# A change to a kernel

A Trainium2 kernel in raw Bass. Each change is traced through the code before it is run; then its result is given, and at the end why.

## The inputs

From the reference program:

~~~python
kernel_name = 'mk_conv_preact_d4_conv_nchw16_r2_52a106'
~~~

The reference program's inputs, by name, type and shape:

~~~text
x: float32 [8, 16, 64, 64]
L0_conv_W: float32 [4, 4, 48, 48, 3, 3]
L0_conv_b: float32 [4, 4, 48]
L1_conv_weight: float32 [16, 16, 3, 3]
L2_conv_base_weight: float32 [16, 16, 9, 9]
L2_conv_spline_weight: float32 [16, 16, 9, 9, 8]
L2_conv_spline_scaler: float32 [16, 16, 9, 9]
L2_conv_bias_weight: float32 [16]
L3_conv_combinator: float32 [16, 144]
L3_conv_bias: float32 [16]
~~~

## The kernel

This version passes the check below. Parts that the changes do not touch are left out, as marked.

~~~python
from contextlib import ExitStack
import numpy as np
import concourse.bass as bass
from concourse import mybir
P = 128
C = 16
WD = 64
HT = 64
PIX = 512
B = 8
K3 = 3
NG = 3
KC = K3 * C
TAPS = 9
RAW_COLUMNS = KC * TAPS
ONE_COLUMNS = C * TAPS
TURN_ROWS = 66
TRIPLE = 3
HALO = 2 * C
# ... lines 20 to 33 left out
RX = 32
RW = RX + 1
TS = RQ * RW
# ... lines 37 to 40 left out
LEAD = 1 + TS
HALF = B // 2
PIECE = 2 * SEG
SLOTS_K = 4
SLOTS_F = 3
SLOTS_S = 3
SLOTS_O = 4
STORE_LAG = 4
SLOTS_1 = 3
SSLOT = 2 * SEG + 1
TOP = 1 + EVEN
EXT = TS + 2 * RW
# ... lines 53 to 55 left out
class Cell:
    def __init__(self, k, n_in, outs):
        self.k, self.n_in, self.outs = k, n_in, outs
        self.m = len(outs)
        self.kind = f"{n_in}{self.m}"
        self.pieces = 2 if self.kind == "33" else 1
# ... lines 62 to 65 left out
        self.halves = 2 if self.kind == "33" else 1
# ... lines 67 to 87 left out
def terms(kind, h, s):
    todo = []
    if kind == "33":
        own, rest = (-1, LEAD), (2 * LEAD - 1, 3 * LEAD)
        for dx in range(K3):
            at = shifted(own, s, dx)
            todo += [(0, at, P, dx * 96), (1, at, P, dx * 96), (0, at, P, 288 + dx * 96)]
    if kind == "13":
        rest = (h * HOFF - 1, SEG + h * HOFF)
    if kind in ("33", "13"):
        first = 576 if kind == "33" else 0
# ... lines 99 to 102 left out
    if kind in ("22", "21", "31"):
        n = 2 if kind == "22" else 3
# ... lines 105 to 108 left out
    if kind == "12":
# ... lines 110 to 113 left out
    if kind == "31":
# ... lines 115 to 119 left out
COPIES = {"33": [(1, 2 * LEAD, 2 * LEAD, 2 * LEAD), (0, 2 * LEAD, 3 * LEAD, LEAD - 1),
# ... lines 121 to 125 left out
COLUMNS = {"33": 4 * LEAD, "13": 2 * SEG, "12": PATCH, "22": PATCH, "21": PATCH, "31": 2 * PATCH}
OWN_COLUMNS = {"33": 2 * LEAD, "31": PATCH}
# ... lines 128 to 133 left out
def build(nc, x, l0w, l0b, l1w, l2base, l2spline, l2scale, l2bias, l3w, l3bias, consts, out):
# ... lines 135 to 140 left out
    for cell in cells:
# ... lines 142 to 145 left out
    LAT = nc.dram_tensor("lattice", (n_rows, 2 * SEG), F32, kind="Internal").ap()
    LATS = LAT.rearrange("x (s f) -> (x s) f", s=2)
    TP = {}
    for cell in cells:
        columns = 288 if cell.m == 3 else 512
        if cell.kind == "31":
            TP[cell.k] = [nc.dram_tensor(f"taps{cell.k}{g}", (2, 2, n, C, 2, columns), F32, kind="Internal").ap()
                          for g, n in (("a", 2), ("b", 1))]
        else:
            shape = (2, 4, cell.n_in, C, columns) if cell.m == 3 else (2, 2, cell.n_in, C, 2, columns)
            TP[cell.k] = [nc.dram_tensor(f"taps{cell.k}", shape, F32, kind="Internal").ap()]
    TPK = nc.dram_tensor("taps_kan", (2, 2, KC, FEATS * 4 * C), F32, kind="Internal").ap()
    pieces_before, chunks_before, stores_before = [0], [0], [0]
    for cell in cells:
        stores_before.append(stores_before[-1] + cell.stores)
        for b in range(B):
            pieces_before.append(pieces_before[-1] + cell.pieces)
            chunks_before.append(chunks_before[-1] + cell.chunks)
    TOTP, TOTCH = pieces_before[-1], chunks_before[-1]
    halves_before, copied_before, last_user, user = [0], [0], [], {}
    for s in range(STEPS):
        cell = cells[s // B]
        halves = [(halves_before[s] + i) % SLOTS_K for i in range(cell.halves)]
        last_user.append(max((user[q] for q in halves if q in user), default=None))
        user.update((q, s) for q in halves)
        halves_before.append(halves_before[s] + cell.halves)
        copied_before.append(copied_before[s] + (cell.pieces if COPIES[cell.kind] else 0))
    def piece_step(i):
        return max(s for s in range(STEPS) if pieces_before[s] <= i)
    def chunks_to(i):
        s = piece_step(i)
        return chunks_before[s] + cells[s // B].chunks * (i - pieces_before[s] + 1) // cells[s // B].pieces
# ... lines 178 to 200 left out
    with ctx:
        def sb(name, shape, dt=F32):
            return ctx.enter_context(nc.sbuf_tensor(name, shape, dt))
        def sem(name):
            return ctx.enter_context(nc.semaphore(name))
        X = sb("X", [P, B, PIX])
        S = sb("S", [P, SLOTS_K * PIECE + SLOTS_S * SSLOT])
        F = sb("F", [P, SLOTS_F * FSLOT], F32R)
        WA = sb("WA", [P, WA_SIZE], F32R)
        WX = sb("WX", [P, 8 * P + 1600], F32R)
        W3 = sb("W3", [P, 2, 4, P], F32R)
# ... lines 212 to 244 left out
        W1 = WX[:, 0:8 * P].rearrange("p (a t m) -> p a t m", a=2, m=P)
# ... lines 246 to 251 left out
        FZ = F[:, :].rearrange("p (s f) -> p s f", s=SLOTS_F)
        FP = FZ[:, :, 0:2 * PIECE].rearrange("p s (a f) -> p s a f", a=2)
        F1 = FZ[:, :, 2 * PATCH:FSLOT].rearrange("p s (a f) -> p s a f", a=2)
        F1_OWN, F1_HALO = F1[:, :, :, RW:RW + TS], F1[:, :, :, EXT:EXT + TS]
# ... lines 256 to 262 left out
        GROUP_TILES = (FR[:, 0:2], FL[:, 0:2])
# ... lines 264 to 277 left out
            return FL[:, 2] if g == 0 else FS
        def halo_tile(t):
            return halo_pair(t // 2)[:, t % 2] if t < PAIRS - 1 else FR[:, 2, 1]
        def l3_slot(b):
            return L3S[max(0, b - B + 3)]
        PB = [ctx.enter_context(nc.psum_tensor(f"PB{i}", [P, 512], F32)) for i in range(8)]
        OUT_BANK = PB[0:2]
        SPLINE_BANK = (PB[5], PB[6], PB[0])
        RING_BANK = PB[3:7]
        LAST_BANK = PB[3:5]
        BIAS_BANK = PB[0]
        STAT_BANK = (PB[7], PB[2])
        TR_BANK = PB[7]
        channel_loaded = [sem(f"channel_loaded{i}") for i in range(XPARTS)]
        x_loaded = [sem(f"x_loaded{i}") for i in range(2)]
        x_split, x_split_act = sem("x_split"), sem("x_split_act")
        idf_loaded, const_loaded, bias_loaded = sem("idf_loaded"), sem("const_loaded"), sem("bias_loaded")
        raw_loaded = [sem("raw_loaded0"), sem("raw_loaded1")]
        single_loaded = sem("single_loaded")
        raw_clear = sem("raw_clear")
        kan_loaded = sem("kan_loaded")
        kan_ready = sem("kan_ready")
        pool_step = sem("pool_step")
        pool_const = sem("pool_const")
        bias_rep = sem("bias_rep")
        bias_done = sem("bias_done")
        bias_ready = sem("bias_ready")
        st_clear, xn_clear = sem("st_clear"), sem("xn_clear")
        kr_clear = sem("kr_clear")
        wt_clear = sem("wt_clear")
        w2_clear = sem("w2_clear")
        wa_clear = sem("wa_clear")
        ns_clear = sem("ns_clear")
        ns3_clear = sem("ns3_clear")
        l3_clear = sem("l3_clear")
        image_stored = [sem(f"image_stored{b}") for b in range(B)]
        input_stored = [sem(f"input_stored{i}") for i in range(2)]
        image_loaded = [sem(f"image_loaded{q}") for q in range(SLOTS_K)]
        tp_stored = sem("tp_stored")
        w_loaded = [sem("w_loaded0"), sem("w_loaded1")]
        w0_loaded = sem("w0_loaded")
        w1_loaded, w2_loaded, w3_loaded = sem("w1_loaded"), sem("w2_loaded"), sem("w3_loaded")
        mv_ready = sem("mv_ready")
        group_ready = sem("group_ready")
        nv_ready = sem("nv_ready")
        pool_norm = sem("pool_norm")
        norm_ready = sem("norm_ready")
        xn_act, xn_dve = sem("xn_act"), sem("xn_dve")
# ... lines 326 to 331 stand in the diff
        added = [sem(f"added{blk}") for blk in range(3)]
        turned = sem("turned")
        turned_hi = sem("turned_hi")
        turned_lo = sem("turned_lo")
        l1_ns, l1_hi, l1_lo, l1_done = sem("l1_ns"), sem("l1_hi"), sem("l1_lo"), sem("l1_done")
        l1_halo = [sem(f"l1_halo{z}") for z in range(SLOTS_1)]
        l3_ns, l3_hi, l3_lo, l3_done = sem("l3_ns"), sem("l3_hi"), sem("l3_lo"), sem("l3_done")
        l3_halo = [sem(f"l3_halo{z}") for z in range(3)]
        k_ns = sem("k_ns")
        kan_u = sem("kan_u")
        kan_a2, kan_v2 = sem("kan_a2"), sem("kan_v2")
        near, far, feat_ready = sem("near"), sem("far"), sem("feat_ready")
        feat_hi, feat_lo = sem("feat_hi"), sem("feat_lo")
        tanh_ready, silu_ready = sem("tanh_ready"), sem("silu_ready")
        silu_hi, silu_lo = sem("silu_hi"), sem("silu_lo")
        edge_ready, edge_step, edge_done = sem("edge_ready"), sem("edge_step"), sem("edge_done")
        tile_used = sem("tile_used")
        halo_rows = [sem(f"halo_rows{r}") for r in range(KAN_SETS + 1)]
        out_staged = sem("out_staged")
        stored = [sem("stored0"), sem("stored1")]
        stored_pool = [sem("stored_pool0"), sem("stored_pool1")]
        block = ctx.enter_context(nc.Block())
        def dma_total(dmas):
            return 16 * len(list(dmas))
        def raw_slot(s):
            first = halves_before[s] % SLOTS_K * PIECE
            return flat[:, first:first + cells[s // B].halves * PIECE]
        def raw_view(s, h):
            cell, raw = cells[s // B], raw_slot(s)
            if cell.kind == "33":
                return raw.rearrange("p (t f) -> p t f", t=4)[:, :, h * HOFF:h * HOFF + LEAD]
            return raw[0:cell.in_rows, 0:COLUMNS[cell.kind]]
        def piece_view(s, h, part):
            cell, slot = cells[s // B], (pieces_before[s] + h) % SLOTS_F
            first = part * (PATCH if cell.kind == "21" else PIECE)
            to = FZ[0:cell.in_rows, slot, first:first + COLUMNS[cell.kind]]
            return to.rearrange("p (t f) -> p t f", t=4) if cell.kind == "33" else to
        def xn_rows(r, s, h):
            at = r * PIECE + s * (SEG + 1) + h * EVEN
            return wide(XN[:, at:at + TS])[:, :, 0:RX]
        def channel_rows(r, s, h):
            return XC.rearrange("p (q h r w s) -> p h r s q w", h=2, r=2, w=RX, s=2)[:, h, r, s]
        def row_halves(b, s):
            return OT[:, b % 2].rearrange("p y (w s) -> p s y w", s=2)[:, s]
        XN_ORDER = [(r, s, h) for r in range(2) for s in range(2) for h in range(2)]
        def staged(s):
            return ST[:, s % SLOTS_S]
        def target_row(p, b, o, r):
# ... lines 380 to 500 left out
        def cell_spread(cell):
            def to(rows, at, n, t=None):
# ... lines 503 to 506 left out
            if cell.m == 3:
                if cell.n_in == 3:
                    for part in range(2):
                        for g, rows in enumerate((low, high)):
                            yield to(rows, part * 288, 288), taps[part, :, g]
                at, g = (576, 2) if cell.n_in == 3 else (0, 0)
                for rows in (low, high):
                    yield to(rows, at, 288), taps[0, :, g]
                yield to(low, at + 288, 192), taps[1, :, g, :, 96:288]
                yield to(high, at + 288, 96), taps[1, :, g, :, 0:96]
            elif cell.kind == "22":
                for part in range(2):
                    src = taps[part].rearrange("r g c s (t f) -> (r g c s) t f", t=4)
                    for dy in range(2):
                        yield to(every, (part * 2 + dy) * 2 * P, 2 * P, 4), src[:, :, dy * 2 * HALO:(dy + 1) * 2 * HALO]
            elif cell.kind == "12":
                hi, lo = (taps[part].rearrange("r g c s (t f) -> (r g c s) t f", t=4) for part in range(2))
                for dy in range(2):
                    cols = slice(dy * 2 * HALO, (dy + 1) * 2 * HALO)
                    for rows in (low, high):
                        yield to(rows, dy * 2 * P, 2 * P, 4), hi[:, :, cols]
                    yield to(low, (4 + dy) * P, P, 2), lo[:, 0:2, cols]
                    yield to(high, (4 + dy) * P, P, 2), lo[:, 2:4, cols]
            else:
                for part in range(2):
                    src = taps[part].rearrange("r g c s (u f) -> (r g c s) u f", u=4)
                    for dy in range(3):
                        yield to(every, (part * 3 + dy) * 2 * P, 2 * P, 4), src[:, :, dy * HALO:dy * HALO + 4 * C]
                if cell.n_in == 3:
                    hi, lo = (TP[cell.k][1][part].rearrange("r g c s (u f) -> (r g c s) u f", u=4) for part in range(2))
                    for dy in range(3):
                        cols = slice(dy * HALO, dy * HALO + 4 * C)
                        for rows in (low, high):
                            yield to(rows, (12 + dy * 2) * P, 2 * P, 4), hi[:, :, cols]
                        yield to(low, (18 + dy) * P, P, 2), lo[:, 0:2, cols]
                        yield to(high, (18 + dy) * P, P, 2), lo[:, 2:4, cols]
        def single_spread(to):
            for part in range(2):
                src = WT[0:C, part, 0:720].bitcast(F32).rearrange("p (x f) -> p x f", x=5)
                for s in range(2):
                    blocks = [(s * 4 * C + y * C, 0, 4 - y) for y in range(4)]
                    blocks += [(side * HALO + s * C, 2, (5, 0)[side]) for side in range(2)]
                    for row, tile, first in blocks:
                        dst = to[row:row + C, part, tile:tile + 2, :].bitcast(F32)
# ... lines 551 to 594 left out
        def group_halos(g):
            for odd in range(2):
                own = GROUP_TILES[g][:, odd].rearrange("p t a f -> p (t a) f")
                halo = halo_pair(g)[odd * 4 * C:(odd + 1) * 4 * C].rearrange("p t a f -> p (t a) f")
                yield from image_halos(own, halo)
        def circular_halos(z):
            for side, y in enumerate((3, 0)):
                for s in range(2):
                    rows = slice(s * 4 * C + y * C, s * 4 * C + (y + 1) * C)
                    to = slice(side * HALO + s * C, side * HALO + (s + 1) * C)
                    yield (F1[to, z, :, EXT:EXT + TS].bitcast(F32),
                           F1[rows, z, :, 2 * RW * side:2 * RW * side + TS].bitcast(F32))
        def image_halos(own, halo):
            for side, y in enumerate((3, 0)):
                for s in range(2):
                    src = own[s * 4 * C + y * C:s * 4 * C + (y + 1) * C].bitcast(F32)
                    dst = halo[side * HALO + s * C:side * HALO + (s + 1) * C].bitcast(F32)
# ... lines 612 to 633 left out
        def _(sp):
# ... lines 635 to 647 left out
            def l1_halos(j):
                z = j % SLOTS_1
                sp.wait_ge(l1_lo, j + 1)
                for dst, src in circular_halos(z):
                    sp.dma_start(dst, src).then_inc(l1_halo[z], 16)
# ... lines 653 to 657 left out
            for s in range(STEPS):
# ... lines 659 to 662 left out
                if before is not None and COPIES[cells[before // B].kind]:
                    sp.wait_ge(raw_read, copied_before[before + 1])
                elif before is not None:
                    sp.wait_ge(lo_ready, pieces_before[before + 1])
# ... lines 667 to 681 left out
            def l3_halos(b):
                slot = l3_slot(b)
                sp.wait_ge(l3_lo, b + 1)
                for dst, src in image_halos(slot[:, 0], slot[:, 1]):
                    sp.dma_start(dst, src).then_inc(l3_halo[max(0, b - B + 3)], 16)
            for b in range(B):
# ... lines 688 to 690 left out
                for g in range(KAN_SETS):
                    if b:
                        sp.wait_ge(tile_used, used(b - 1, f"halo{g}"))
# ... lines 694 to 713 left out
        def _(pool):
# ... lines 715 to 735 left out
            def clear_taps(name):
                n = TURN_AT[name]
                before = TURNS[n - 2]
                if before in ("circular", "conv"):
                    loaded, to = (w1_loaded, W1) if before == "circular" else (w3_loaded, W3)
                    pool.wait_ge(loaded, dma_total(single_spread(to)))
# ... lines 742 to 754 left out
            def spread_single(name, b):
                to, loaded = (W1, w1_loaded) if name == "circular" else (W3, w3_loaded)
                if b == 0:
                    pool.wait_ge(turned_hi, TURN_AT[name])
                    pool.wait_ge(turned_lo, TURN_AT[name])
                dmas = list(single_spread(to))
                for dst, src in dmas[share(len(dmas), b, 3):share(len(dmas), b + 1, 3)]:
                    pool.dma_start(dst, src).then_inc(loaded, 16)
            o0 = 0
            o1 = o0 + NJ * 81 * BASES
            o2 = o1 + NJ * 81
            o3 = o2 + NJ * 81
            kan_flat = KS[:, :]
            assert o3 + FEATS * 9 * NJ <= 1782
            SPL = kan_flat[:, o0:o1].rearrange("o (j a n s) -> o j a n s", j=NJ, a=9, n=9)
            SPF = kan_flat[:, o0:o1].rearrange("o (q s) -> o q s", s=BASES)
            SCL = kan_flat[:, o1:o2]
            BAS = kan_flat[:, o2:o3]
            BAV = BAS.rearrange("o (j a n) -> o j a n", j=NJ, a=9)
            SUM = SPF.rearrange("o (j a n) s -> o j a (n s)", j=NJ, a=9)
            TWO = kan_flat[:, o3:o3 + FEATS * 9 * NJ].rearrange("o (q j) -> o q j", j=NJ)
            def load_kan(groups):
                for g in groups:
                    js, rows = slice(g * NJ, (g + 1) * NJ), slice(C * g, C * (g + 1))
                    pool.dma_start(kan_flat[rows, o0:o1],
                                   l2spline[:, js].rearrange("o j a n s -> o (j a n s)")).then_inc(kan_loaded, 16)
                    pool.dma_start(SCL[rows], l2scale[:, js].rearrange("o j a n -> o (j a n)"))\
                        .then_inc(kan_loaded, 16)
                    pool.dma_start(BAS[rows], l2base[:, js].rearrange("o j a n -> o (j a n)")).then_inc(kan_loaded, 16)
            def kan_scale():
                pool.wait_ge(kan_loaded, 3 * 16 * (C // NJ))
                scl = SCL.rearrange("o (q s) -> o q s", s=1).broadcast_to([P, NJ * 81, BASES])
                pool.tensor_tensor(SPF, SPF, scl, ALU.mult).then_inc(pool_step, 1)
            def kan_sum(rows):
                for a in rows:
                    pool.wait_ge(pool_step, 2 * a - 1)
                    pool.tensor_tensor(SUM[:, :, 0], SUM[:, :, 0], SUM[:, :, a], ALU.add).then_inc(pool_step, 1)
                    pool.tensor_tensor(BAV[:, :, 0], BAV[:, :, 0], BAV[:, :, a], ALU.add).then_inc(pool_step, 1)
            def kan_order():
                pool.wait_ge(pool_step, 17)
                n = BASES * 9
                for j in range(NJ):
                    dst = TWO[:, 0:n, j].rearrange("o (s d k) -> o s d k", s=BASES, d=K3)
                    src = SPL[:, j, 0].rearrange("o (k d) s -> o s d k", d=K3)
                    pool.tensor_scalar(dst, src, 1.0 / 6.0, None, ALU.mult)
                    dst = TWO[:, n:n + 9, j].rearrange("o (d k) -> o d k", d=K3)
                    last = pool.tensor_scalar(dst, BAV[:, j, 0].rearrange("o (k d) -> o d k", d=K3), 1.0, None,
                                              ALU.mult)
                last.then_inc(pool_step, 1)
            def kan_mask(groups):
                pool.wait_ge(pool_step, 18)
                kan = KAN[:, :, :].rearrange("o q (k c) -> o (q k) c", c=C)
# ... lines 807 to 812 stand in the diff
            def spread_kan(what, b, parts):
                if b == 0:
                    pool.wait_ge(tp_stored, tp_after["kan"])
                    pool.wait_ge(w2_clear, (3, 4, 5)[what])
                dmas = list(kan_spread(what))
                for dst, src in dmas[share(len(dmas), b, parts):share(len(dmas), b + 1, parts)]:
                    pool.dma_start(dst, src).then_inc(w2_loaded, 16)
            store_taps("cell0")
            norm(slice(1, 2), slice(0, 1), 1)
            clear_taps("cell1")
            for dst, src in cell_spread(cells[0]):
                pool.dma_start(dst, src).then_inc(w0_loaded, 16)
            store_taps("cell1")
            for s in range(STEPS):
# ... lines 827 to 832 stand in the diff
                    load_kan(range(4))
                if k == 5 and b == 1:
                    load_kan(range(4, 8))
                if k == 5 and b == 3:
                    kan_scale()
                    kan_sum(range(1, 4))
                if k == 5 and b == 4:
                    kan_sum(range(4, 9))
                if k == 5 and b == 5:
                    kan_order()
                if k == 5 and b == 6:
                    kan_mask(range(4))
                if k == 5 and b == 7:
                    kan_mask(range(4, 8))
                if (k, b) in X_LOADS:
                    load_x(X_LOADS[k, b])
                if k + 1 < NC and k != 12:
                    spread_cell(k + 1, b, 5)
                if k == 11:
                    spread_cell(13, b, 8)
                for name, at in (("circular", 5 * B + 6), ("conv", 9 * B + 7)):
                    if at <= s < at + 3:
                        spread_single(name, s - at)
                if k == 11 and b == 6:
                    pool.wait_ge(kan_ready, 2)
                    for r in range(2):
                        last = pool.memset(KS[:, r * TS:(r + 1) * TS], 0.0)
                    last.then_inc(ns_clear, 1)
                if k == 12 and b in (2, 4):
                    clear_w2(b // 2 - 1)
                if k == 14 and b in (0, 2):
                    clear_w2(2 + b // 2)
                if k == 14 and b >= 4:
                    spread_kan(0, b - 4, 4)
                if k == 15 and b == 0:
                    clear_w2(4)
                if k == 15 and b < 4:
                    spread_kan(1, b, 4)
                if k == 15 and b >= 4:
                    spread_kan(2, b - 4, 4)
                if b >= 2 and (k, b - 2) in TURN_STEPS and TURN_STEPS[k, b - 2] not in ("circular", "conv"):
                    store_taps(TURN_STEPS[k, b - 2])
                if k < NC - 1:
                    pool.wait_ge(evac_done, chunks_before[s + 1])
                else:
                    if b >= 1:
                        norm_event(0, b - 1)
                    if b >= 5:
# ... lines 881 to 883 left out
            pool.wait_ge(out_done, TOTCH)
# ... lines 885 to 894 left out
            pool.wait_ge(l1_done, 6)
            edge_rows(0)
            pool.tensor_copy(NHALF[:, 0:1], NHALF[:, 1:2]).then_inc(edge_done, 1)
            pool.wait_ge(l1_done, B)
            pool.wait_ge(tp_stored, tp_after[TURNS[-1]])
            pool.wait_ge(w3_loaded, dma_total(single_spread(W3)))
# ... lines 901 to 926 left out
        def _(act):
# ... lines 928 to 947 left out
            def split_hi(s, h):
                i = pieces_before[s] + h
                if h == 0:
                    act.wait_ge(image_loaded[halves_before[s] % SLOTS_K], loads_after[s])
                if i >= SLOTS_F:
                    act.wait_ge(out_done, chunks_to(i - SLOTS_F))
                act.activation(piece_view(s, h, 0), raw_view(s, h), ACT.Copy).then_inc(hi_ready, 1)
            def evacuate(s, chunks):
                k, b = divmod(s, B)
                cell = cells[k]
                to = staged(s)[0:cell.rows]
                for c in chunks:
                    n = chunks_before[s] + c
                    at = 1 + (c // 2 * HOFF + c % 2 * (SEG + 1) if cell.m == 3 else c * HOFF)
                    act.wait_ge(out_done, n + 1)
                    act.activation(wide(to[:, at:at + TS])[:, :, 0:RX], pixels(RING_BANK[n % SLOTS_O][0:cell.rows, :]),
                                   ACT.Relu, bias=BIAS[0:cell.rows, k:k + 1]).then_inc(evac_done, 1)
            def l1_rows(j):
                ns, z = NS1[j % 2], j % SLOTS_1
# ... lines 967 to 970 left out
                for s in range(2):
                    rows = slice(s * 4 * C, (s + 1) * 4 * C)
                    to, source = (RX, 0) if s == 0 else (0, RX - 1)
                    last = normalise(wide(ns)[rows, :, to:to + 1], pixels(X[rows, j])[:, :, source:source + 1], j, rows)
                last.then_inc(l1_ns, 1)
                act.wait_ge(l1_ns, j + 1)
                if j >= SLOTS_1:
                    act.wait_ge(l1_done, j - SLOTS_1 + 1)
                act.activation(F1[:, z, 0, 0:RW], ns[:, TS - RW:TS], ACT.Copy)
                act.activation(F1[:, z, 0, RW + TS:EXT], ns[:, 0:RW], ACT.Copy)
                act.activation(F1_OWN[:, z, 0], ns, ACT.Copy).then_inc(l1_hi, 1)
# ... lines 982 to 1007 left out
            def feature_hi(n):
# ... lines 1009 to 1013 left out
                elif g == 0:
                    act.wait_ge(out_done, TOTCH)
                else:
                    act.wait_ge(l1_done, B)
                act.activation(GROUP_TILES[g][:, :, :, 0], U2[n % 2].rearrange("p (o t f) -> p o t f", o=2, t=2),
                               ACT.Relu).then_inc(feat_hi, 1)
            def l3_rows(b):
# ... lines 1021 to 1025 left out
                if 0 < b <= B - 3:
                    act.wait_ge(l3_done, b)
                act.activation(l3_slot(b)[:, 0, 0], NS3, ACT.Copy).then_inc(l3_hi, 1)
# ... lines 1029 to 1040 left out
            for i in range(2):
                split_hi(piece_step(i), i - pieces_before[piece_step(i)])
            act.wait_ge(st_clear, 1)
            act.wait_ge(bias_ready, 1)
            for s in range(STEPS):
# ... lines 1046 to 1053 left out
                for h in range(cell.pieces):
                    ahead = pieces_before[s] + h + 2
                    if ahead < TOTP:
                        split_hi(piece_step(ahead), ahead - pieces_before[piece_step(ahead)])
# ... lines 1058 to 1110 left out
        def _(dve):
# ... lines 1112 to 1114 left out
            def clear_weights():
# ... lines 1116 to 1118 left out
                nc.vector.memset(W1[4 * C:P, :, 2:4].bitcast(F32), 0.0)
                nc.vector.memset(W3[:, :, :, :].bitcast(F32), 0.0).then_inc(wa_clear, 1)
# ... lines 1121 to 1178 left out
                nc.vector.tensor_copy(BN_REP[:, yi], BN_IN[:, :])
                last = nc.vector.tensor_copy(OB_REP[:, yi], OB_IN[:, :])
            last.then_inc(bias_rep, 1)
            turned_lo_part("cell1")
            clear_weights()
            def edge_values():
                u, w, f, cube = (EDGE[:, i, :] for i in range(4))
                nc.vector.scalar_tensor_tensor(f, CB[:, 0:BASES], -1.0, CB[:, 0:BASES], ALU.mult, ALU.max)\
                    .then_inc(dve_step, 1)
                dve.wait_ge(dve_step, next(steps))
                nc.vector.tensor_scalar(u, f, 2.0, 2.0, ALU.min, ALU.subtract)
                nc.vector.tensor_scalar(w, f, 1.0, 1.0, ALU.min, ALU.subtract).then_inc(dve_step, 1)
                dve.wait_ge(dve_step, next(steps))
                nc.vector.tensor_tensor(f, u, u, ALU.mult)
                nc.vector.tensor_tensor(cube, w, w, ALU.mult).then_inc(dve_step, 1)
                dve.wait_ge(dve_step, next(steps))
                nc.vector.tensor_tensor(f, f, u, ALU.mult)
                nc.vector.scalar_tensor_tensor(cube, cube, 4.0, w, ALU.mult, ALU.mult).then_inc(dve_step, 1)
                dve.wait_ge(dve_step, next(steps))
                nc.vector.tensor_tensor(f, cube, f, ALU.subtract).then_inc(dve_step, 1)
                dve.wait_ge(dve_step, next(steps))
                nc.vector.tensor_copy(EDGE_HI[:, :], f).then_inc(dve_step, 1)
                dve.wait_ge(dve_step, next(steps))
                nc.vector.tensor_tensor(cube, f, EDGE_HI[:, :].bitcast(F32), ALU.subtract).then_inc(dve_step, 1)
                dve.wait_ge(dve_step, next(steps))
                for part, value in enumerate((EDGE_HI[:, :].bitcast(F32), cube)):
                    for odd in range(2):
                        rows = slice(odd * 4 * C, (odd + 1) * 4 * C)
                        last = nc.vector.tensor_copy(EDGE_ROW[rows, :, part],
                                                     value[rows].rearrange("p (t o) -> p t o", o=2)[:, :, odd])
                last.then_inc(edge_ready, 1)
            def split_lo(i):
                s = piece_step(i)
                cell, h = cells[s // B], i - pieces_before[s]
                slot = i % SLOTS_F
                dve.wait_ge(hi_ready, i + 1)
                own = OWN_COLUMNS.get(cell.kind)
                lo, raw, hi = piece_view(s, h, 1), raw_view(s, h), piece_view(s, h, 0).bitcast(F32)
                if own is None:
                    last = nc.vector.tensor_tensor(lo, raw, hi, ALU.subtract)
                elif cell.kind == "33":
                    nc.vector.tensor_tensor(lo[:, 0:2], raw[:, 0:2], hi[:, 0:2], ALU.subtract)
                    last = nc.vector.tensor_tensor(lo[0:4 * C, 2:4], raw[0:4 * C, 2:4], hi[0:4 * C, 2:4],
                                                   ALU.subtract)
                else:
                    nc.vector.tensor_tensor(lo[:, 0:own], raw[:, 0:own], hi[:, 0:own], ALU.subtract)
                    last = nc.vector.tensor_tensor(lo[0:4 * C, own:], raw[0:4 * C, own:], hi[0:4 * C, own:],
# ... lines 1226 to 1232 stand in the diff
            def l1_split_lo(j):
                dve.wait_ge(l1_hi, j + 1)
                z = j % SLOTS_1
                ns, hi, lo = NS1[j % 2], F1[:, z, 0].bitcast(F32), F1[:, z, 1]
                nc.vector.tensor_tensor(lo[:, 0:RW], ns[:, TS - RW:TS], hi[:, 0:RW], ALU.subtract)
                nc.vector.tensor_tensor(lo[:, RW + TS:EXT], ns[:, 0:RW], hi[:, RW + TS:EXT], ALU.subtract)
                nc.vector.tensor_tensor(lo[:, RW:RW + TS], ns, hi[:, RW:RW + TS], ALU.subtract).then_inc(l1_lo, 1)
            def l1_update(j):
                dve.wait_ge(l1_done, j + 1)
                nc.vector.tensor_tensor(X[:, j], OUT_BANK[j % 2][:, :], X[:, j], ALU.add).then_inc(added[1], 1)
                dve.wait_ge(added[1], j + 1)
                image_stats(1, j)
            split_lo(0)
            dve.wait_ge(bias_done, 1)
            bank = BIAS_BANK[:, 0:NG * C].rearrange("p (a r g) -> p a r g", a=4, r=4)
            bias = BIAS[:, :].rearrange("p (a r) -> p a r", a=4)
            for g in range(NG):
                rows = slice(32 * g, 32 * (g + 1))
                nc.vector.tensor_copy(bias[rows, 0:3, 1:3], bank[rows, 0:3, 1:3, g])
            for r, g in ((0, DOWN), (3, UP)):
                last = nc.vector.tensor_scalar(bias[:, 0:3, r], bank[:, 0:3, r, g], SIDE[:, 1:2], None, ALU.mult)
            last.then_inc(dve_step, 1)
            dve.wait_ge(dve_step, next(steps))
            for r in (0, 3):
                nc.vector.scalar_tensor_tensor(bias[:, 0:3, r], bank[:, 0:3, r, RIGHT], SIDE[:, 0:1], bias[:, 0:3, r],
                                               ALU.mult, ALU.add)
            nc.vector.tensor_copy(bias[:, 3, 0:3], bank[:, 3, 0:3, DOWN])
            nc.vector.tensor_copy(bias[:, 3, 3:4], bank[:, 3, 3:4, RIGHT])
            nc.vector.tensor_copy(OB[:, :], BIAS_BANK[:, 64:66]).then_inc(bias_ready, 1)
            split_lo(1)
            for s in range(STEPS):
                k, b = divmod(s, B)
                for ahead in range(pieces_before[s] + 2, min(pieces_before[s + 1] + 2, TOTP)):
                    split_lo(ahead)
                if (k, b) in TURN_STEPS:
                    turned_lo_part(TURN_STEPS[k, b])
                if (k, b) == (8, 3):
                    edge_values()
                if (k, b) in X_SPLITS:
                    image = X_SPLITS[k, b]
                    dve.wait_ge(x_loaded[image % 2], 4 * 16 * (image // 2 + 1))
                    dve.wait_ge(xn_act, 1)
                    nc.vector.tensor_copy(pixels(X[0:4 * C, image]), row_halves(image, 0)).then_inc(x_split, 1)
                if k == NC - 1:
                    if b >= 5:
                        l1_update(b - 5)
                    if b >= 1:
# ... lines 1280 to 1297 left out
            def l3_split_lo(b):
                dve.wait_ge(l3_hi, b + 1)
                slot = l3_slot(b)
                nc.vector.tensor_tensor(slot[:, 0, 1], NS3, slot[:, 0, 0].bitcast(F32), ALU.subtract).then_inc(l3_lo, 1)
            def last_update(b):
                dve.wait_ge(l3_done, b + 1)
# ... lines 1304 to 1307 left out
                for s in range(2):
                    rows = slice(s * 4 * C, (s + 1) * 4 * C)
                    last = nc.vector.scalar_tensor_tensor(
                        OT[:, b % 2].rearrange("p y (w s) -> p s y w", s=2)[:, s],
                        pixels(LAST_BANK[b % 2][rows, :]), OB[rows, 1:2], pixels(X[rows, b]), ALU.add, ALU.add)
                last.then_inc(out_staged, 1)
            def feature_lo(n):
                g = n % KAN_SETS
                dve.wait_ge(feat_hi, n + 1)
                to = GROUP_TILES[g]
                full = U2[n % 2].rearrange("p (o t f) -> p o t f", o=2, t=2)
                for odd in range(2):
                    last = nc.vector.scalar_tensor_tensor(to[:, odd, :, 1], full[:, odd], 0.0,
                                                          to[:, odd, :, 0].bitcast(F32), ALU.max, ALU.subtract)
# ... lines 1322 to 1388 left out
        def _(pe):
# ... lines 1390 to 1398 left out
            def turn(name):
# ... lines 1400 to 1418 left out
                else:
                    k = int(name[4:])
                    cell = cells[k]
                    pe.wait_ge(raw_loaded[k % 2], raw_after[k])
                    if k == 2:
                        pe.wait_ge(single_loaded, 32)
                    for at in range(TAPS if k >= 2 else 0):
                        x, y = divmod(at, K3)
                        tap = (2 - y) * K3 + (x if cell.m == 3 else 2 - x)
                        at_tap = RAW_AT[k % 2] + tap
                        rows = TAP_TILE[0:KC, at_tap:at_tap + TURN_ROWS * TAPS:TAPS]
                        if cell.m == 3:
                            to = TR_BANK[0:TURN_ROWS, x * TAPS * C:(x + 1) * TAPS * C]\
                                .rearrange("p (o f) -> p o f", o=3)[:, :, y * C:(y + 1) * C]
                        else:
                            to = TR_BANK[0:TURN_ROWS, at * cell.m * C:(at * cell.m + NG) * C]
                        last = nc.tensor.matmul(to, rows, IDF[:, :], start=True, stop=True, is_transpose=True)
                    raw = RAW[k % 2][:, :].rearrange("o (i t) -> o t i", t=TAPS)
                    groups = [g for g, _, _ in cell.outs]
                    step = groups[1] - groups[0] if cell.m > 1 else 1
                    pick = IDF[:, :].rearrange("o (g c) -> o g c", c=C)[:, groups[0]:groups[-1] + 1:step]
                    for q in range(TAPS if k < 2 else 0):
                        ky, kx = divmod(q, K3)
                        if cell.m == 3:
                            to = view.rearrange("p (x o) f -> p x o f", o=3)[:, kx, :, (2 - ky) * C:(3 - ky) * C]
                        elif cell.m == 2:
                            to = view[:, 2 - kx, (2 - ky) * HALO:(3 - ky) * HALO]
                        else:
                            to = view[:, 2 - kx, (2 - ky) * C:(3 - ky) * C]
                        last = nc.tensor.matmul(to, raw[:, q, 0:cell.n_in * C], pick, start=True, stop=True)
                last.then_inc(turned, 1)
            PRODUCTS = ((0, 0), (0, 1), (1, 0))
            def products(bank, todo, open_, close):
                todo = [(weights[wp], moving[fp]) for weights, moving in todo for wp, fp in PRODUCTS]
                for n, (weights, moving) in enumerate(todo):
                    last = nc.tensor.matmul(pixels(bank[:, :]), weights, moving,
                                            start=open_ and n == 0, stop=close and n == len(todo) - 1)
                return last
            def at_shift(tile, rows, dx):
                return [wide(tile[0:rows, part])[:, :, dx:dx + RX] for part in range(2)]
            def cell_step(s):
                k, b = divmod(s, B)
                cell = cells[k]
                if s == 0:
                    pe.wait_ge(w0_loaded, dma_total(cell_spread(cells[0])))
                elif b == 0:
                    pe.wait_ge(w_loaded[k % 2], w_after[k])
                per_piece = cell.chunks // cell.pieces
                for p in range(cell.pieces):
# ... lines 1468 to 1473 stand in the diff
                            pe.wait_ge(evac_done, n - SLOTS_O + 1)
                        bank = pixels(RING_BANK[n % SLOTS_O][0:cell.rows, :])
                        h, parity = (c, 0) if cell.m < 3 else divmod(c, 2)
                        todo = terms(cell.kind, h, parity)
                        for j, (part, at, rows, tile) in enumerate(todo):
                            first = W_AT[k] + tile
                            base = part * (PATCH if cell.kind == "21" else PIECE) + at
                            last = nc.tensor.matmul(bank, WA[0:rows, first:first + cell.rows],
# ... lines 1482 to 1500 stand in the diff
                             start=True, stop=True).then_inc(group_ready, 1)
            turn("cell1")
            pe.wait_ge(bias_rep, 1)
            nc.tensor.matmul(BIAS_BANK[:, 0:NG * C], BN_REP.rearrange("k y c -> k (y c)"), IDF[:, :],
                             start=True, stop=True)
            nc.tensor.matmul(BIAS_BANK[:, 64:66], OB_REP.rearrange("k y c -> k (y c)"), IDF[0:2, 0:2],
                             start=True, stop=True).then_inc(bias_done, 1)
            pe.wait_ge(wa_clear, 1)
            def keep_warm(bank, n):
                for i in range(n):
                    nc.tensor.matmul(bank[:, :], W3[:, 0, 0], W3[:, 0].rearrange("p t m -> p (t m)"),
                                     start=True, stop=True)
            keep_warm(PB[2], 8)
            for s in range(STEPS):
                k, b = divmod(s, B)
                if b == 0 and k in (1, 5):
                    keep_warm(PB[2], 10 if k == 1 else 18)
                cell_step(s)
                if (k, b) in TURN_STEPS:
                    turn(TURN_STEPS[k, b])
                if k == NC - 1:
                    if b == 0:
                        pe.wait_ge(w1_loaded, dma_total(single_spread(W1)))
                        pe.wait_ge(bias_ready, 1)
                    if b >= 1:
                        group_means(0, b - 1)
                    if b >= 5:
                        group_means(1, b - 5)
                    if b == 4:
                        keep_warm(PB[1], 10)
                    if b >= 4:
                        l1_step(b - 4)
            group_means(0, B - 1)
            l1_step(B - 4)
            pe.wait_ge(evac_done, TOTCH)
            pe.wait_ge(w3_loaded, dma_total(single_spread(W3)))
            l1_step(B - 3)
            group_means(1, 3)
            keep_warm(PB[3], 24)
            l1_step(B - 2)
            group_means(1, 4)
            keep_warm(PB[3], 4)
            l1_step(B - 1)
            pe.wait_ge(w2_loaded, W2_DMAS)
            pe.wait_ge(w3_loaded, dma_total(single_spread(W3)))
            def own_weights(t, dx):
                return [W2[:, own_tile(part, order_at(t), 1 - dx):][:, 0:P] for part in range(2)]
            def halo_step(bank, t, close):
                todo = [([W2[:, halo_weights(part, t, 1 - dx):][:, 0:P] for part in range(2)],
                         at_shift(halo_tile(t), P, dx)) for dx in range(2)]
                return products(bank, todo, False, close)
# ... lines 1552 to 1561 stand in the diff
                    pe.wait_ge(halo_rows[KAN_SETS], (b + 1) * 64)
                    halo_step(bank, PAIRS - 1, False)
                pe.wait_ge(halo_rows[g], (b + 1) * 8 * 16)
                halo_step(bank, 2 * g, False)
                halo_step(bank, 2 * g + 1, g == 1).then_inc(tile_used, 1)
            pe.wait_ge(evac_done, TOTCH)
            for b in range(B):
                bank = SPLINE_BANK[b % 3]
                if b >= 2:
                    group_means(2, b - 2)
                if b == 2:
                    pe.wait_ge(added[1], B - 1)
                if b >= 3:
                    pe.wait_ge(added[2], b - 2)
                for g in range(KAN_SETS):
                    pe.wait_ge(feat_hi, KAN_SETS * b + g + 1)
                    pe.wait_ge(feat_lo, KAN_SETS * b + g + 1)
                    todo = [(own_weights(t, dx), at_shift(feature(t), P, dx))
                            for t in range(GROUP * g, GROUP * (g + 1)) for dx in range(2)]
                    products(bank, todo, g == 0, False).then_inc(tile_used, 1)
                    if g == 0:
                        if b < 2:
                            group_means(1, (5, 7)[b])
                        if b == 1:
                            pe.wait_ge(edge_done, 2)
                        if b:
                            halo_steps(b - 1, 0)
                            halo_steps(b - 1, 1)
                        pe.wait_ge(silu_hi, b + 1)
                        pe.wait_ge(silu_lo, b + 1)
                        todo = [(own_weights(BASES, dx), at_shift(feature(BASES), P, dx)) for dx in range(2)]
                        products(bank, todo, False, False).then_inc(tile_used, 1)
                        if b >= 3:
                            l3_step(b - 3)
                if b == 0:
                    group_means(1, 6)
                    keep_warm(PB[3], 16)
            group_means(2, B - 2)
            halo_steps(B - 1, 0)
            halo_steps(B - 1, 1)
            l3_step(B - 3)
            group_means(2, B - 1)
            l3_step(B - 2)
            l3_step(B - 1)
_INS = ["x", "L0_conv_W", "L0_conv_b", "L1_conv_weight", "L2_conv_base_weight", "L2_conv_spline_weight",
        "L2_conv_spline_scaler", "L2_conv_bias_weight", "L3_conv_combinator", "L3_conv_bias"]
def shape_constants():
    n_sel = TRIPLE * P + NG * 3 * HALO
# ... lines 1610 to 1637 left out
def kernel(**inputs):
# ... lines 1639 to 1642 left out
    for name in _INS:
        a = np.ascontiguousarray(inputs[name])
        arrays[f"in_{name}"] = a
        args.append(nc.dram_tensor(f"in_{name}", a.shape, mybir.dt.from_np(a.dtype), kind="ExternalInput").ap())
    consts = shape_constants()
    arrays["in_consts"] = consts
    args.append(nc.dram_tensor("in_consts", consts.shape, mybir.dt.float32, kind="ExternalInput").ap())
    out = nc.dram_tensor("out_0", (B, C, YI * YB, WD), mybir.dt.float32, kind="ExternalOutput").ap()
# ... lines 1651 to 1653 left out
~~~

## The check

Each version is built for the chip and then run in the instruction-level simulator with its race detector on. The run must end, and the outputs must be finite and agree with the reference within bounds. A version can fail by a data race, a semaphore race, a deadlock, NaN or inf, wrong values, a read of memory that it has not written, or a refusal by the build. The simulator fills memory that was never written with NaN and refuses most reads of bytes that still belong to an earlier tile.

## Change 1, to the kernel above

~~~diff
--- before.py
+++ after.py
@@ -326,6 +326,7 @@
         dve_step = sem("dve_step")
         hi_ready = sem("hi_ready")
         lo_ready = sem("lo_ready")
+        copy_ready = sem("copy_ready")
         raw_read = sem("raw_read")
         out_done = sem("out_done")
         evac_done = sem("evac_done")
@@ -807,6 +808,13 @@
                 for g in groups:
                     last = pool.tensor_scalar(kan[:, :, g * NJ:(g + 1) * NJ], TWO, OWN[:, g:g + 1], None, ALU.mult)
                 last.then_inc(kan_ready, 1)
+            def copy_high(s):
+                i = pieces_before[s]
+                part, to, source, n = COPIES["13"][0]
+                pool.wait_ge(out_done, chunks_to(i - SLOTS_F))
+                pool.wait_ge(hi_ready, i + 1)
+                pool.tensor_copy(FP[4 * C:P, i % SLOTS_F, part, to:to + n],
+                                 FP[0:4 * C, i % SLOTS_F, 0, source:source + n]).then_inc(copy_ready, 1)
             def clear_w2(n):
                 first, last = CLEARS[n]
                 pool.memset(W2[:, first:last].bitcast(F32), 0.0).then_inc(w2_clear, 1)
@@ -827,6 +835,8 @@
                 k, b = divmod(s, B)
                 if b == 0 and k:
                     pool.wait_ge(out_done, chunks_before[s])
+                if B <= s + 2 < 4 * B:
+                    copy_high(s + 2)
                 if (k, b) in TURN_STEPS:
                     clear_taps(TURN_STEPS[k, b])
                 if k == 5 and b == 0:
@@ -1226,7 +1236,7 @@
                                                    ALU.subtract)
                 if COPIES[cell.kind]:
                     last.then_inc(raw_read, 1)
-                for part, to, source, n in COPIES[cell.kind]:
+                for part, to, source, n in COPIES[cell.kind][1 if cell.kind == "13" else 0:]:
                     last = nc.vector.tensor_copy(FP[4 * C:P, slot, part, to:to + n],
                                                  FP[0:4 * C, slot, 0, source:source + n])
                 last.then_inc(lo_ready, 1)
@@ -1468,6 +1478,8 @@
                     i = pieces_before[s] + p
                     pe.wait_ge(hi_ready, i + 1)
                     pe.wait_ge(lo_ready, i + 1)
+                    if cell.kind == "13":
+                        pe.wait_ge(copy_ready, s - B + 1)
                     for c in range(per_piece):
                         n = chunks_before[s] + p * per_piece + c
                         if n >= SLOTS_O:
@@ -1482,19 +1494,21 @@
                                                     wide(FZ[0:rows, i % SLOTS_F, base:base + TS])[:, :, 0:RX],
                                                     start=j == 0, stop=j == len(todo) - 1)
                         last.then_inc(out_done, 1)
-            def single_step(bank, weights, own, halo):
+            def own_part(bank, weights, own):
                 todo = [((weights[:, 0, 1 - dx], weights[:, 1, 1 - dx]), at_shift(own, P, dx)) for dx in range(2)]
                 products(bank, todo, True, False)
+            def halo_part(bank, weights, halo):
                 todo = [((weights[:, 0, 3 - dx], weights[:, 1, 3 - dx]), at_shift(halo, P, dx))
                         for dx in range(2)]
                 return products(bank, todo, False, True)
             def l1_step(j):
                 z = j % SLOTS_1
                 pe.wait_ge(l1_lo, j + 1)
-                pe.wait_ge(l1_halo[z], 4 * 16 * (j // SLOTS_1 + 1))
                 if j >= 2:
                     pe.wait_ge(added[1], j - 1)
-                single_step(OUT_BANK[j % 2], W1, F1_OWN[:, z], F1_HALO[:, z]).then_inc(l1_done, 1)
+                own_part(OUT_BANK[j % 2], W1, F1_OWN[:, z])
+                pe.wait_ge(l1_halo[z], 4 * 16 * (j // SLOTS_1 + 1))
+                halo_part(OUT_BANK[j % 2], W1, F1_HALO[:, z]).then_inc(l1_done, 1)
             turn("cell0")
             pe.wait_ge(mv_ready, 1)
             nc.tensor.matmul(STAT_BANK[1][:, 2:4], PAIR_MEAN, MV[:, 1, :],
@@ -1552,10 +1566,13 @@
             def l3_step(b):
                 z = max(0, b - B + 3)
                 pe.wait_ge(l3_lo, b + 1)
-                pe.wait_ge(l3_halo[z], 4 * 16 * (b + 1 if z == 0 else 1))
                 if b >= 2:
                     pe.wait_ge(out_staged, b - 1)
-                single_step(LAST_BANK[b % 2], W3, l3_slot(b)[:, 0], l3_slot(b)[:, 1]).then_inc(l3_done, 1)
+                own_part(LAST_BANK[b % 2], W3, l3_slot(b)[:, 0])
+                if b == B - 1:
+                    keep_warm(PB[5], 12)
+                pe.wait_ge(l3_halo[z], 4 * 16 * (b + 1 if z == 0 else 1))
+                halo_part(LAST_BANK[b % 2], W3, l3_slot(b)[:, 1]).then_inc(l3_done, 1)
             def halo_steps(b, g):
                 bank = SPLINE_BANK[b % 3]
                 if g == 1:
~~~

### Trace

1. Hunks in order:
 - New semaphore `copy_ready`.
 - New Pool function `copy_high(s)`. It waits on `out_done` and `hi_ready`, then copies rows 0:64 of part 0 of F slot `i % SLOTS_F` into rows 64:128 of the same slot, using `COPIES["13"][0]`.
 - The Pool step loop calls `copy_high(s + 2)` when `B <= s + 2 < 4 * B`.
 - DVE `split_lo` skips entry 0 of COPIES for kind "13".
 - PE `cell_step` waits `copy_ready >= s - B + 1` for kind "13".
 - `single_step` is split into `own_part` and `halo_part`. In `l1_step` the `l1_halo` wait moves between them (PB0, PB1, F1, W1).
 - `l3_step` gets the same move of `l3_halo`, plus `keep_warm(PB[5], 12)` for b == 7.

2. Which steps does Pool copy? B = 8, so s + 2 runs over 8..31, the steps of cells 1, 2 and 3. Pool makes 24 increments, at its iterations 6 to 29. DVE and PE choose by `cell.kind == "13"` instead. The question is whether cells 1, 2 and 3 are all of kind "13". The Cell list is left out, but the bias code shows the output counts.

3. BIAS is viewed as `p (a r)` with four a and four r, and `evacuate` uses column `k:k + 1`, so k = 4a + r. For r = 1, 2 and a < 3, the bias is filled in three 32-row groups by `bias[rows, 0:3, 1:3]`. These cells have m = 3. For r in (0, 3), it is filled by `tensor_scalar(bias[:, 0:3, r], bank[:, 0:3, r, g], SIDE[:, 1:2]...)` and then the RIGHT term with `SIDE[:, 0:1]`. That is a choice between two groups: DOWN or UP, and RIGHT. So cells 0, 3, 4, 7, 8 and 11 have m = 2. Cell 3 is a = 0, r = 3.

4. Kind is `f"{n_in}{self.m}"`, so a cell with m = 2 cannot be "13". The kinds named in the code fit this grid: "12" for 0 and 3, "13" for 1 and 2, "22" and "33" in the middle, "21" and "31" at the end. Cell 13 as "31" agrees with its separate `spread_cell(13, b, 8)`. Cell 3 is therefore a two-output cell, and Pool still performs eight "13" copies on its slots, for steps 24..31.

5. Cells 1 and 2 first. For s = 8, Pool waits `out_done` for piece i - 3, so the old reader of the slot has finished, and `hi_ready >= i + 1`, so ACT has written the source. PE waits `copy_ready >= 1`. Step 15 needs 8 and step 23 needs 16. One Pool increment per step in order gives exactly those counts. The reuse of a slot by ACT waits `out_done`, which PE posts after its `copy_ready` wait. DVE no longer writes entry 0's range. These sixteen steps are ordered.

6. Can Pool stall the pipeline here? At Pool iteration s it waits for the high split of s + 2. ACT issues that split at iteration s, after `out_done` for piece s - 1. Weights for cell 1 are issued by Pool at iterations 0..4, before the first copy at iteration 6. PE step 8 therefore does not wait on something behind its own `copy_ready`. No cycle appears in the printed waits.

7. Now cell 3, s = 24. Pool at iteration 22 waits `hi_ready` and the slot's old `out_done`, reads rows 0:64 of part 0 and writes rows 64:128. PE at step 24 waits `hi_ready` and `lo_ready` but not `copy_ready`, because the kind is not "13". PE can finish step 24 and post `out_done` while the Pool copy is pending or running.

8. Who touches those bytes next? `split_hi` for the piece three later (step 27; cells 3 and 4 have one piece per step) has the same slot. Its wait is `act.wait_ge(out_done, chunks_to(i - SLOTS_F))`, which PE satisfies without Pool. ACT then writes `piece_view(s, h, 0)`, part 0 of the slot, the part that Pool is reading. That is a write against a read with no ordering wait. It holds even though the exact numbers in `COPIES["13"][0]` are left out, so long as its source lies in the patch columns written for cell 3.

9. Could another chain order Pool with ACT? PE waits for Pool-issued weight DMAs only at b == 0, `pe.wait_ge(w_loaded[k % 2], w_after[k])`. Cell 4's spread orders step 32, not steps 25 to 31. ACT's Pool-dependent waits in view, such as `st_clear`, come before the loop. The shared `hi_ready` orders ACT before Pool, never Pool before ACT. Engines run independently and synchronise only through semaphores, as the Trainium skill's architecture page states, so timing luck closes nothing.

10. The destination has the same gap. DVE's `split_lo` for cell 3 runs its full COPIES list after the same `hi_ready`; if the "12" list writes `FP[4 * C:P, slot, ...]`, as the high weight rows suggest, Pool and DVE write the same rows side by side. PE reads P rows of the slot without `copy_ready`. The exact ranges are unseen, so the ACT pair stands as the clearest case.

11. Does step 10 turn into wrong values or stale reads first? The Pool copy would move finite, already written data for the most part, and the detector judges order rather than values. A count error is absent too: the extra eight increments of `copy_ready` have no waiter.

12. `l1_step`: `own_part` opens the bank with start on its first matmul, and `halo_part` continues with open false in the same bank. Only a semaphore wait lies between. The own tile needs `l1_lo`, which stays before it; the halo columns are read only after `l1_halo`. The `added[1]` wait still precedes the first write to the bank. Closed.

13. `l3_step`: for b = 7 the group is open in PB4 while `keep_warm` writes PB5. On the Trainium skill's PSUM page a first matmul clears bits only in its own bank, so the open sum survives. PB5 last held spline image 6 (6 % 3 = 0). `l3_lo >= 8` comes from DVE on normalised image 7, late in its queue; the line that reads PB5 is left out. No fault is shown.

14. The Pool operand sits in SBUF, so Pool may access it, and both sides start at a multiple of 32 partitions. The Trainium skill does not give a rule that forbids this copy.

15. Weighing: cells 1 and 2 are ordered by `copy_ready`, and the matmul splits hold. The range `4 * B` takes in cell 3, whose PE step does not wait for Pool, so a Pool access of F races with ACT's refill and probably with DVE and PE. It needs no special schedule, since the order is missing on all of them. The forecast is a data race on F during cell 3.

Verdict before the run: it fails with a data race (chance of passing: 12 in 100).

### Result

The version failed with a data race.

~~~text
RaceCondition: Single-core race (core 0)
WRITE(F) without proper synchronization with prior op WRITE(F) which is DVE instruction #133, but this WRITE is only synchronized with DVE instructions through #125.
Prior Instruction I-4967 : DVE TensorCopy out=[dt.float32r@F_set+851204:[[13266, 64], [1, 1089]]] in=[dt.float32r@F_set:[[13266, 64], [1, 1089]]] 
Current Instruction I-2152 :  PL TensorCopy wait:S[hi_ready]>=25 out=[dt.float32r@F_set+851204:[[13266, 64], [1, 2180]]] in=[dt.float32r@F_set:[[13266, 64], [1, 2180]]]  update:S[copy_ready]++1
~~~

## Trying a fix

Steps 7 and 10 found this: the Pool copy waiting `hi_ready` >= 25 is step 24, cell 3. Its write meets DVE instruction #133 on rows 64:128 of `F` at 2180, 2180 columns against 1089. The guard must select kind "13", as DVE and PE do.

~~~diff
--- before.py
+++ after.py
@@ -836,5 +836,5 @@
                 if b == 0 and k:
                     pool.wait_ge(out_done, chunks_before[s])
-                if B <= s + 2 < 4 * B:
+                if s + 2 < STEPS and cells[(s + 2) // B].kind == "13":
                     copy_high(s + 2)
                 if (k, b) in TURN_STEPS:
~~~

Pool then copies only where DVE omits the entry and PE waits for `copy_ready`, so step 24 has one writer again. The PE count `s - B + 1` needs the kind "13" steps to be exactly those of cells 1 and 2, which the bias layout supports. A later race hidden by this one is possible in the split matmul groups or at `keep_warm(PB[5], 12)`, but the waits on `l3_lo` and `added[2]` appear to order that bank. Chance of passing: 88 in 100.

The patched version passed the check.

By the new guard, `copy_high` runs only where DVE skips the entry and PE waits, and the pass bears this out; the patched version was not run on a chip. The patch cures the fault and keeps the eight copies each for cells 1 and 2; it gives up only those of cell 3. The list of cells is left out, but the pass supports that no later cell is "13": PE would wait there for a count that Pool never reaches, such as 33 at step 40. The split matmul groups and `keep_warm(PB[5], 12)` passed along with it, but no run tested them alone. The try named `added[2]` among the waits that order `PB[5]`; the printed PE waits on it stop at 5, short of image 6, so of the two only `l3_lo` can order that bank, and the DVE lines that would show it are partly left out.

## Why change 1 failed

The rule comes from the message: two engines' writes to one place need an ordering. Pool's waits at step 24 are `out_done` for piece 21 and `hi_ready`, and neither follows DVE's copies for piece 24. Before the change, DVE made every copy in queue order and `lo_ready` released PE.

On a chip, the two copies shown take the same source over the shared 1089 columns. A Pool copy late enough to meet a refilled slot could do damage, since no wait prevents it (not run), so harm is unclear.

The trace in hindsight. The forecast was right. Steps 2 to 4 decided it: the copy range covers 24 steps, while cell 3 is not of kind "13".

The pair reported is the one in step 10, Pool against DVE. Step 10 left it open because "The exact ranges are unseen"; the message settles it, with both writes starting at element 851204. The refill by ACT that step 8 describes is a further unordered pair, likely but not named. It is gone in the patched version, where Pool no longer copies for cell 3.

Steps 3 and 4 inferred the kinds from the bias code; the 1089-column DVE copy at step 24 agrees. Step 9 relied on ACT loop lines that are partly left out.

To carry over. When one engine takes over a write that another engine skips by a kind test, check that the new issuer's step range selects exactly the steps of that kind, or that each extra step is ordered in some other way. Here an extra step has neither the skip nor the new wait, and a missing step would leave the bytes unwritten and the waiter short of its count.
